# A change to a kernel

A Trainium2 kernel in raw Bass. Each change is traced through the code before it is run; then its result is given, and at the end why.

## The inputs

From the reference program:

~~~python
kernel_name = 'mk_adj_resnorm_d4_adj_r2_69b877'
~~~

The reference program's inputs, by name, type and shape:

~~~text
x: float32 [16, 512, 128]
adj: float32 [16, 512, 512]
L0_gnn_W: float32 [7, 144, 128]
L0_gnn_W_edges: float32 [7, 16]
L0_gnn_b: float32 [512, 128]
L1_gnn_bn1_gamma: float32 [128]
L1_gnn_bn1_beta: float32 [128]
L1_gnn_bn1_mean: float32 [128]
L1_gnn_bn1_var: float32 [128]
L1_gnn_w1: float32 [128, 128]
L1_gnn_b1: float32 [128]
L1_gnn_bn2_gamma: float32 [128]
L1_gnn_bn2_beta: float32 [128]
L1_gnn_bn2_mean: float32 [128]
L1_gnn_bn2_var: float32 [128]
L1_gnn_w2: float32 [128, 128]
L1_gnn_b2: float32 [128]
L1_gnn_w_skip: float32 [128, 128]
L1_gnn_b_skip: float32 [128]
L2_gnn_eps: float32 [1]
L2_gnn_W1: float32 [128, 256]
L2_gnn_b1: float32 [256]
L2_gnn_W2: float32 [256, 128]
L2_gnn_b2: float32 [128]
L3_gnn_w_se: float32 [3, 128]
L3_gnn_b_se: float32 [3]
L3_gnn_conv1_w: float32 [128, 128, 1]
L3_gnn_bn1_g: float32 [128]
L3_gnn_bn1_b: float32 [128]
L3_gnn_bn1_m: float32 [128]
L3_gnn_bn1_v: float32 [128]
L3_gnn_conv2_w: float32 [128, 128, 17]
L3_gnn_bn2_g: float32 [128]
L3_gnn_bn2_b: float32 [128]
L3_gnn_bn2_m: float32 [128]
L3_gnn_bn2_v: float32 [128]
L3_gnn_w_msg: float32 [128, 128]
L3_gnn_b_msg: float32 [128]
L3_gnn_w_ih: float32 [384, 256]
L3_gnn_b_ih: float32 [384]
L3_gnn_w_hh: float32 [384, 128]
L3_gnn_b_hh: float32 [384]
~~~

## The kernel

This version passes the check below. Parts that the changes do not touch are left out, as marked.

~~~python
from contextlib import ExitStack
import numpy as np
import concourse.bass as bass
from concourse import mybir
F32 = mybir.dt.float32
F16 = mybir.dt.float16
BF16 = mybir.dt.bfloat16
I32 = mybir.dt.int32
ALU = mybir.AluOpType
ACT = mybir.ActivationFunctionType
AX_X = mybir.AxisListType.X
P = 128
B, N, C = 16, 512, 128
T = N // P
NREL = 7
REL = 16
TAPS, PAD = 17, 8
SX = 16.0
SW = 256.0
SE = 1024.0
DOWN = 1.0 / SW
LRELU = 0.3
# ... lines 23 to 29 stand in the diff
for _n, _w in (("rel", NREL * C), ("gcn1", 2 * C), ("gcn2", C), ("gin1", 2 * C), ("gin2", 2 * C),
               ("conv1", C), ("conv2", TAPS * C), ("msg", C), ("se", 4), ("ih_conv", 3 * C),
               ("ih_nmp", 3 * C), ("hh", 3 * C), ("eye", C)):
# ... lines 33 to 58 stand in the diff
def adj_resnorm(nc, x, xT, adj, adjT, weights, edge_w, edge_f, bias_rows, vecs, gin_b2, rel_b, ident, masks,
                bn_eps, out):
    ctx = ExitStack()
    with ctx:
        def sb(name, shape, dt=F32):
            return ctx.enter_context(nc.sbuf_tensor(name, shape, dt))
        def sem(name):
            return ctx.enter_context(nc.semaphore(name))
        shared = sb("shared", [P, 11 * N])
        w_raw = shared[:, 0:NW]
        w_hi = sb("w_hi", [P, NW], F16)
# ... lines 70 to 83 stand in the diff
        bn_shift = sb("bn_shift", [P, 4])
        bn_tmp = sb("bn_tmp", [P, 4])
# ... lines 86 to 90 left out
        gin_b2_sb = sb("gin_b2_sb", [P, C])
        rel_b_sb = sb("rel_b_sb", [P, T, C])
# ... lines 93 to 105 stand in the diff
        a_in = sb("a_in", [P, T, N])
        at_in = sb("at_in", [P, T, N])
        x_in = sb("x_in", [P, T, C])
        xT_in = sb("xT_in", [P, N])
        a_hi, a_lo = sb("a_hi", [P, T, N], F16), sb("a_lo", [P, T, N], F16)
        at_hi, at_lo = sb("at_hi", [P, T, N], F16), sb("at_lo", [P, T, N], F16)
        bt_hi, bt_lo = sb("bt_hi", [P, T, N], F16), sb("bt_lo", [P, T, N], F16)
# ... lines 113 to 121 stand in the diff
        rel_max = sb("rel_max", [P, T, C])
        y1, y2, y3 = (sb(f"y{k}", [P, T, C]) for k in (1, 2, 3))
# ... lines 124 to 132 left out
        x2_hi, x2_lo = sb("x2_hi", [P, T, C], F16), sb("x2_lo", [P, T, C], F16)
        x2_bias = sb("x2_bias", [P, T, C])
        agg_hi, agg_lo = sb("agg_hi", [P, N], F16), sb("agg_lo", [P, N], F16)
# ... lines 136 to 141 stand in the diff
        feat_rest = sb("feat_rest", [P, T, 4])
        feat_sq = sb("feat_sq", [P, T, 3])
# ... lines 144 to 150 left out
        msg, g1 = (shared[:, k * N:(k + 1) * N].rearrange("p (t c) -> p t c", t=T) for k in (9, 10))
# ... lines 152 to 159 left out
        msg_hi, msg_lo = sb("msg_hi", [P, T, C], F16), sb("msg_lo", [P, T, C], F16)
        h1_hi, h1_lo = sb("h1_hi", [P, N + 2 * PAD], F16), sb("h1_lo", [P, N + 2 * PAD], F16)
# ... lines 162 to 170 stand in the diff
        pb = ctx.enter_context(nc.psum_tensor("pb", [P, 2, N], F32))
        pc = ctx.enter_context(nc.psum_tensor("pc", [P, 2, N], F32))
        dist_bank = [pc[:, 0], pb[:, 0], pc[:, 0], pb[:, 0]]
# ... lines 174 to 180 stand in the diff
            ax_psum ax_hi_done ax_lo_done atx_psum atx_hi_done atx_lo_done y1_done
            x1_done x1_hi_done x1_lo_done p1_psum p1_hi_done p1_lo_done
# ... lines 183 to 208 left out
        dve_step = sem("dve_step")
# ... lines 210 to 214 left out
        class Counts:
            def __init__(self, eng, i):
# ... lines 217 to 222 left out
                else:
                    at = {k: eng.snap(i + k) for k in range(-3, 3)}
                    for value in at.values():
                        eng.to_reg(value)
                    self.has_in = self.has_a = self.has_b = self.has_c = self.has_d = True
# ... lines 228 to 235 stand in the diff
            for i in range(B - 1, B + 3):
                iteration(i)
# ... lines 238 to 247 stand in the diff
                    g = i + 1
                    if c.again_in:
                        sp.wait_ge(s["a_lo_done"], c.prev_in)
                    sp.dma_start(a_in[:], adj[g].rearrange("(t p) m -> p t m", p=P)).then_inc(s["a_loaded"], 16)
                    if c.again_in:
                        sp.wait_ge(s["x_lo_done"], c.prev_in)
                        sp.wait_ge(s["xT_lo_done"], c.prev_in)
                        sp.wait_ge(s["x_bias_done"], c.prev_in)
                    sp.dma_start(x_in[:], x[g].rearrange("(t p) c -> p t c", p=P)).then_inc(s["x_loaded"], 16)
                    sp.dma_start(xT_in[:], xT[g]).then_inc(s["x_loaded"], 16)
                    if c.again_in:
                        sp.wait_ge(s["at_lo_done"], c.prev_in)
                    sp.dma_start(at_in[:], adjT[g].rearrange("(t p) m -> p t m", p=P)).then_inc(s["at_loaded"], 16)
                if c.has_b:
                    if c.again_b:
                        sp.wait_ge(kern_done[T - 1], c.prev_b)
                    else:
                        sp.wait_ge(s["ranks_done"], 1)
                    sp.dma_start(at_keep[:], adjT[i - 1].rearrange("(t p) m -> p t m", p=P))\
                        .then_inc(s["at_kept"], 16)
# ... lines 268 to 289 stand in the diff
                return ins.then_inc(pool_step, 1)
            def lo_part(dst, src, hi):
                return nc.gpsimd.tensor_tensor(dst, src, hi, ALU.subtract)
# ... lines 293 to 315 left out
            def iteration(i):
# ... lines 317 to 349 left out
                if c.has_b:
                    pool.wait_ge(s["x2_done"], c.n_b)
                    nc.gpsimd.tensor_tensor(x2_bias[:], x2[:], gin_b2_sb[:].unsqueeze(1).to_broadcast([P, T, C]),
                                            ALU.add).then_inc(s["x2_bias_done"], 1)
                if c.has_in:
# ... lines 355 to 357 left out
                    nc.gpsimd.tensor_tensor(x_bias[:], x_in[:], rel_b_sb[:], ALU.add).then_inc(s["x_bias_done"], 1)
# ... lines 359 to 364 left out
                if c.has_b:
                    pool.wait_ge(seed_done[2], c.n_b)
                    newton_steps(2, SX).then_inc(norm_done[2], 1)
                if steps[0]:
# ... lines 369 to 385 stand in the diff
                    ins = nc.scalar.activation(dst[:, t], src[:, t], ACT.Identity, scale=rstd[k][:, t:t + 1],
                                               bias=shift[k][:, t:t + 1])
# ... lines 388 to 394 left out
            def kernel_hi(t, c):
                act.wait_ge(kern_done[t], c.n_c)
                hi_from(kern_hi[:, t], kern[:, t], 1.0).then_inc(kern_hi_done[t], 1)
            def iteration(i):
# ... lines 399 to 408 left out
                if c.has_a:
                    act.wait_ge(s["ax_psum"], c.n_a)
                    hi_from(ax_hi[:], pa[:, 0]).then_inc(s["ax_hi_done"], 1)
                if c.has_c:
                    act.wait_ge(s["x3T_psum"], c.n_c)
                    hi_from(x3T[:], pb[:, 0], 1.0).then_inc(s["x3T_done"], 1)
                    hi_from(x3T_hi[:], pb[:, 0], 1.0).then_inc(s["x3T_hi_done"], 1)
                if c.has_a:
# ... lines 417 to 423 stand in the diff
                        .then_inc(s["h1_done"], 1)
                    act.wait_ge(s["h1_done"], c.n_c)
                    hi_from(h1_hi[:, PAD:PAD + N], h1, 1.0).then_inc(s["h1_hi_done"], 1)
# ... lines 427 to 431 left out
                if c.has_b:
                    act.wait_ge(s["p2_psum"], c.n_b)
                    hi_from(p2_hi[:], pb[:, 0]).then_inc(s["p2_hi_done"], 1)
                if c.has_in:
                    adjacency(a_in, a_hi, 0, range(2, T)).then_inc(s["a_hi_done"], 1)
                if c.has_c:
                    act.wait_ge(s["featT_psum"], c.n_c)
                    hi_from(left_rows[:], pc[:, 0].bitcast(BF16)[0:KD, 0:N], 1.0).then_inc(s["left_done"], 1)
# ... lines 440 to 470 left out
                if c.has_c:
                    kernel_hi(2, c)
                    act.wait_ge(s["msg_done"], c.n_c)
                    hi_from(msg_hi[:], msg, 1.0).then_inc(s["msg_hi_done"], 1)
                if c.has_a:
# ... lines 476 to 478 left out
                    hi_from(x1_hi[:], x1[:], 1.0).then_inc(s["x1_hi_done"], 1)
                if c.has_c:
# ... lines 481 to 483 left out
                    hi_from(x3_true[:], x3[:], 1.0 / SX).then_inc(s["x3_true_done"], 1)
                if c.has_b:
                    act.wait_ge(s["agg_psum"], c.n_b)
                    hi_from(agg_hi[:], pb[:, 0]).then_inc(s["agg_hi_done"], 1)
                if c.has_a:
                    act.wait_ge(s["p1_psum"], c.n_a)
                    hi_from(p1_hi[:], pa[:, 2]).then_inc(s["p1_hi_done"], 1)
                if c.has_in:
# ... lines 492 to 498 stand in the diff
                        nc.scalar.activation(hid[:, k], pb[:, 1 - k], ACT.Relu, scale=DOWN, bias=gin_b1[:, k:k + 1])\
                            .then_inc(hid_done[k], 1)
                    for k in range(2):
                        act.wait_ge(hid_done[k], c.n_b)
                        hi_from(hid_hi[:, k], hid[:, k], 1.0).then_inc(hid_hi_done[k], 1)
                if c.has_c:
                    act.wait_ge(s["conv_sum_done"], c.n_c)
                    nc.scalar.activation(xc, conv_sum, ACT.Relu, bias=conv2_shift[:]).then_inc(s["xc_done"], 1)
                    act.wait_ge(s["xc_done"], c.n_c)
                    hi_from(xc_hi[:], xc, 1.0).then_inc(s["xc_hi_done"], 1)
                if c.has_a:
                    for k in range(2):
                        bank = pa[:, k].rearrange("p (t h c) -> p t h c", t=2, h=2)
                        act.wait_ge(gcn1_psum[k], c.n_a)
                        nc.scalar.activation(relu_part[:, 2 * k:2 * k + 2], bank[:, :, 0], ACT.Relu,
                                             scale=(1.0 - LRELU) * DOWN).then_inc(relu1_done[k], 1)
                    act.wait_ge(s["g1_done"], c.n_a)
                    hi_from(g1_hi[:], g1, 1.0).then_inc(s["g1_hi_done"], 1)
                if c.has_c:
                    act.wait_ge(s["nmp_psum"], c.n_c)
                    hi_from(nmp_hi[:], pc[:, 0], 1.0 / SE).then_inc(s["nmp_hi_done"], 1)
# ... lines 520 to 522 left out
                if c.has_b:
                    act.wait_ge(norm_done[2], c.n_b)
# ... lines 525 to 531 stand in the diff
            steps = [0]
            def step(ins):
                steps[0] += 1
                ins.then_inc(dve_step, 1)
                return steps[0]
            def rsqrt(dst, src, tmp, gain):
                step(v.tensor_scalar(dst.bitcast(I32), src.bitcast(I32), -0.5, RSQRT_SEED, ALU.mult, ALU.add))
                for k in range(3):
                    dve.wait_ge(dve_step, steps[0])
                    step(v.scalar_tensor_tensor(out=tmp, in0=dst, scalar=-0.5, in1=dst, op0=ALU.mult, op1=ALU.mult))
                    dve.wait_ge(dve_step, steps[0])
                    step(v.tensor_tensor(tmp, tmp, src, ALU.mult))
                    dve.wait_ge(dve_step, steps[0])
                    step(v.scalar_tensor_tensor(out=dst, in0=tmp, scalar=1.5, in1=dst, op0=ALU.add, op1=ALU.mult))
# ... lines 546 to 552 stand in the diff
            dve.wait_ge(dve_step, steps[0])
            rsqrt(bn_scale[:], bn_shift[:], bn_tmp[:], 1.0)
            dve.wait_ge(dve_step, steps[0])
            step(v.tensor_tensor(bn_scale[:], bn_scale[:], vec[:, VEC_GAMMA:VEC_GAMMA + 4], ALU.mult))
            dve.wait_ge(dve_step, steps[0])
            step(v.tensor_tensor(bn_tmp[:], bn_scale[:], vec[:, VEC_MEAN:VEC_MEAN + 4], ALU.mult))
            dve.wait_ge(dve_step, steps[0])
# ... lines 560 to 586 stand in the diff
                                            scalar=mask_sb[0:rows, mask_lo:mask_lo + 1], in1=dst,
                                            op0=ALU.mult, op1=ALU.add))
            def split_rows(width):
                dve.wait_ge(dve_step, steps[0])
                step(v.tensor_scalar(rows_hi[:, 0:width], rows_f[:, 0:width], SW, None, ALU.mult))
                dve.wait_ge(dve_step, steps[0])
# ... lines 593 to 645 stand in the diff
            def norm_stats(k, src, src_scale):
                for t in range(T):
                    step(v.bn_stats(stats[k][:, t], src[:, t]))
                dve.wait_ge(dve_step, steps[0])
                for t in range(T):
                    step(v.bn_aggr(mean_var[k][:, t], stats[k][:, t]))
                dve.wait_ge(dve_step, steps[0])
# ... lines 653 to 655 left out
                dve.wait_ge(dve_step, halved)
                return v.tensor_scalar(rstd[k][:].bitcast(I32), half_var[k][:].bitcast(I32), -0.5, HALF_SEED,
# ... lines 658 to 663 stand in the diff
                    seven = pa[:, f:f + 2].rearrange("p b n -> p (b n)")[:, 0:NREL * C]
                    dve.wait_ge(rel_psum[t], c.n_a)
# ... lines 666 to 673 left out
                def gru(t):
# ... lines 675 to 677 left out
                    dve.wait_ge(dve_step, steps[0])
# ... lines 679 to 738 left out
                if c.has_b:
                    dve.wait_ge(s["relu2_done"], c.n_b)
                    v.scalar_tensor_tensor(out=gcn2_out[:], in0=tiles(pb[:, 1]), scalar=LRELU * DOWN,
                                           in1=relu_part[:], op0=ALU.mult, op1=ALU.add).then_inc(s["gcn2_done"], 1)
# ... lines 743 to 746 left out
                if c.has_b:
                    dve.wait_ge(s["y2_done"], c.n_b)
                    norm_stats(1, y2, SX).then_inc(seed_done[1], 1)
# ... lines 750 to 753 left out
                if c.has_a:
                    dve.wait_ge(s["x_bias_done"], c.n_a)
                    dve.wait_ge(rel_read[T - 1], c.n_a)
                    v.scalar_tensor_tensor(out=y1[:], in0=rel_max[:], scalar=1.0 / (SX * SW), in1=x_bias[:],
                                           op0=ALU.mult, op1=ALU.add).then_inc(s["y1_done"], 1)
                    dve.wait_ge(s["y1_done"], c.n_a)
                    norm_stats(0, y1, 1.0).then_inc(seed_done[0], 1)
                if c.has_c:
                    kernel_tile(2)
                    kernel_tile(3)
                if c.has_in:
                    dve.wait_ge(s["x_hi_done"], c.n_in)
                    lo_from(x_lo[:], x_in[:], x_hi[:], SX).then_inc(s["x_lo_done"], 1)
                if c.has_b:
                    dve.wait_ge(s["x2_hi_done"], c.n_b)
                    v.tensor_tensor(x2_lo[:], x2[:], x2_hi[:], ALU.subtract).then_inc(s["x2_lo_done"], 1)
                if c.has_in:
                    dve.wait_ge(s["a_hi_done"], c.n_in)
                    lo_from(a_lo[:], a_in[:], a_hi[:], SW).then_inc(s["a_lo_done"], 1)
                    dve.wait_ge(s["xT_hi_done"], c.n_in)
                    lo_from(xT_lo[:], xT_in[:], xT_hi[:], SX).then_inc(s["xT_lo_done"], 1)
                if c.has_a:
                    dve.wait_ge(s["x1_hi_done"], c.n_a)
                    v.tensor_tensor(x1_lo[:], x1[:], x1_hi[:], ALU.subtract).then_inc(s["x1_lo_done"], 1)
                if c.has_b:
                    dve.wait_ge(s["agg_hi_done"], c.n_b)
                    lo_from(agg_lo[:], pb[:, 0], agg_hi[:]).then_inc(s["agg_lo_done"], 1)
                if c.has_a:
# ... lines 782 to 784 left out
                    step(v.tensor_copy(bt_lo[:], at_lo[:]))
                    v.tensor_copy(sum_rows_b[:], sum_rows[:]).then_inc(s["bt_done"], 1)
# ... lines 787 to 793 stand in the diff
                    dve.wait_ge(s["at_hi_done"], c.n_in)
                    hi_cols = step(v.tensor_scalar(cols[:, :, 0], scaled, SX / SW, None, ALU.mult))
                    lo_from(at_lo[:], at_in[:], at_hi[:], SW).then_inc(s["at_lo_done"], 1)
                    dve.wait_ge(dve_step, hi_cols)
                    v.scalar_tensor_tensor(out=cols[:, :, 1], in0=scaled, scalar=SX / SW, in1=cols[:, :, 0],
                                           op0=ALU.mult, op1=ALU.subtract).then_inc(s["sum_cols_done"], 1)
                if c.has_c:
                    dve.wait_ge(s["conv2_psum"], c.n_c)
                    v.scalar_tensor_tensor(out=conv_sum, in0=pc[:, 1], scalar=conv2_scale[:], in1=x3T[:],
                                           op0=ALU.mult, op1=ALU.add).then_inc(s["conv_sum_done"], 1)
# ... lines 804 to 824 left out
                if c.has_c:
                    dve.wait_ge(s["nmp_hi_done"], c.n_c)
                    lo_from(nmp_lo[:], pc[:, 0], nmp_hi[:], 1.0 / SE).then_inc(s["nmp_lo_done"], 1)
                if c.has_b:
                    dve.wait_ge(s["x2_bias_done"], c.n_b)
                    dve.wait_ge(s["gin_psum"], c.n_b)
                    v.scalar_tensor_tensor(out=y3[:], in0=tiles(pb[:, 1]), scalar=DOWN, in1=x2_bias[:],
                                           op0=ALU.mult, op1=ALU.add).then_inc(s["y3_done"], 1)
                    dve.wait_ge(s["y3_done"], c.n_b)
                    norm_stats(2, y3, SX).then_inc(seed_done[2], 1)
                if c.has_c:
                    for t in range(T):
                        gru(t)
                if steps[0]:
# ... lines 839 to 845 stand in the diff
                (lh, ll), (rh, rl) = left, right
                nc.tensor.matmul(dst, lh, rh, start=start, stop=False, skip_group_check=skip)
# ... lines 848 to 852 left out
                                   start=(t == 0), stop=stop and t == T - 1)
                return last
# ... lines 855 to 873 stand in the diff
                    pe.wait_ge(s["at_lo_done"], c.n_a)
# ... lines 875 to 877 left out
                    over_nodes(pa[:, 0], (x_hi, x_lo), AT).then_inc(s["ax_psum"], 1)
# ... lines 879 to 887 stand in the diff
                    if t == 0:
                        pe.wait_ge(s["sum_rows_done"], c.n_a)
                        pe.wait_ge(s["xT_lo_done"], c.n_a)
# ... lines 891 to 896 stand in the diff
                    nc.tensor.matmul(pa[:, f + 1, 0:3 * C], sum_rows[:], rank_rel[:, t, 4 * C:], start=True,
# ... lines 898 to 900 left out
                def gcn_p1():
                    pe.wait_ge(s["x1_lo_done"], c.n_a)
                    over_nodes(pa[:, 2], (x1_hi, x1_lo), AT).then_inc(s["p1_psum"], 1)
                def gcn_first():
# ... lines 905 to 916 stand in the diff
                    over_nodes(pb[:, 0], (g1_hi, g1_lo), BT).then_inc(s["p2_psum"], 1)
                def gcn_second():
                    pe.wait_ge(s["p2_lo_done"], c.n_b)
                    if c.has_c:
# ... lines 921 to 927 stand in the diff
                    pe.wait_ge(s["x2_lo_done"], c.n_b)
# ... lines 929 to 1020 left out
                present = {"a": c.has_a, "b": c.has_b, "c": c.has_c}
# ... lines 1022 to 1028 stand in the diff
    from concourse import mybir as _mybir
    from concourse.bass_utils import run_bass_kernel_spmd as _run
# ... lines 1031 to 1041 left out
    weights = _np.ascontiguousarray(_np.concatenate(pieces, axis=1))
    bias = _np.concatenate([a["L1_gnn_b1"], a["L1_gnn_b_skip"], a["L1_gnn_b2"], a["L3_gnn_b_ih"][ih_order],
                            a["L3_gnn_b_hh"], a["L3_gnn_b_msg"], a["L3_gnn_b_se"], _np.zeros(1, _np.float32)])
    norms = ["L1_gnn_bn1_", "L1_gnn_bn2_", "L3_gnn_bn1_", "L3_gnn_bn2_"]
    vecs = [a[p + (q if "L1" in p else q[0])] for q in ("var", "gamma", "beta", "mean") for p in norms]
    vecs += [a["L2_gnn_b1"][:C], a["L2_gnn_b1"][C:], _np.broadcast_to(a["L2_gnn_eps"], (C,))]
    arrays = {
        "x": a["x"],
        "xT": _np.ascontiguousarray(a["x"].transpose(0, 2, 1)),
        "adj": a["adj"],
# ... lines 1052 to 1059 stand in the diff
        "ident": _np.eye(P, dtype=_np.float32),
        "masks": row_masks(),
# ... lines 1062 to 1073 left out
~~~

## The check

Each version is built for the chip and then run in the instruction-level simulator with its race detector on. The run must end, and the outputs must be finite and agree with the reference within bounds. A version can fail by a data race, a semaphore race, a deadlock, NaN or inf, wrong values, a read of memory that it has not written, or a refusal by the build. The simulator fills memory that was never written with NaN and refuses most reads of bytes that still belong to an earlier tile.

## Change 1, to the kernel above

~~~diff
--- before.py
+++ after.py
@@ -23,7 +23,7 @@
 LN_EPS = 1e-5
 RSQRT_SEED = 1597463007.0
 HALF_SEED = RSQRT_SEED - 2 ** 22
-NROW = 2 * 4 * T + 2
+QUAD, ROW_AT, COL_AT, ONE_AT = 32, 0, 16, 20
 BLOCKS = [0, 1, 3, 4, 2, 5, 6]
 WCOLS = {}
 _at = 0
@@ -33,26 +33,29 @@
     WCOLS[_n] = (_at, _at + _w)
     _at += _w
 NW = _at
+NFRONT = WCOLS["gcn2"][1]
 BCOLS = {"gcn1": (0, 2 * C), "gcn2": (2 * C, 3 * C), "ih": (3 * C, 6 * C), "hh": (6 * C, 9 * C),
          "msg": (9 * C, 10 * C), "se": (10 * C, 10 * C + 4)}
 NB = 10 * C + 4
 VEC_VAR, VEC_GAMMA, VEC_BETA, VEC_MEAN, VEC_B1, VEC_EPS = 0, 4, 8, 12, 16, 18
 NV = 19
-MASK_HI_ROW, MASK_LO_ROW, MASK_HI_COL, MASK_LO_COL = 0, T, 2 * T, 3 * T
-MASK_HI_ONE, MASK_LO_ONE, MASK_ROW, MASK_ONE, MASK_FIRST, MASK_SECOND = range(4 * T, 4 * T + 6)
-NM = 4 * T + 6
+(MASK_HI_ROW, MASK_LO_ROW, MASK_HI_COL, MASK_LO_COL, MASK_HI_ONE, MASK_LO_ONE, MASK_ROW, MASK_ONE, MASK_HI_BOTH,
+ MASK_LO_BOTH, MASK_FIRST, MASK_SECOND) = range(12)
+NM = 12
 KD = 36
 KD_RIGHT = 64
 def row_masks():
-    m = np.zeros((NROW, NM), np.float32)
+    m = np.zeros((P, NM), np.float32)
     for t in range(T):
         for j in range(4):
-            m[4 * t + j, (MASK_LO_ROW if j % 2 else MASK_HI_ROW) + t] = 1.0
-            m[4 * T + 4 * t + j, (MASK_LO_COL if j % 2 else MASK_HI_COL) + t] = 1.0
-    m[NROW - 2, MASK_HI_ONE] = 1.0
-    m[NROW - 1, MASK_LO_ONE] = 1.0
-    m[0:4 * T, MASK_ROW] = 1.0
-    m[NROW - 2:, MASK_ONE] = 1.0
+            m[QUAD * t + ROW_AT + j, MASK_LO_ROW if j % 2 else MASK_HI_ROW] = 1.0
+            m[QUAD * t + COL_AT + j, MASK_LO_COL if j % 2 else MASK_HI_COL] = 1.0
+        m[QUAD * t + ONE_AT, MASK_HI_ONE] = 1.0
+        m[QUAD * t + ONE_AT + 1, MASK_LO_ONE] = 1.0
+    m[:, MASK_ROW] = m[:, MASK_HI_ROW] + m[:, MASK_LO_ROW]
+    m[:, MASK_ONE] = m[:, MASK_HI_ONE] + m[:, MASK_LO_ONE]
+    m[:, MASK_HI_BOTH] = m[:, MASK_HI_ROW] + m[:, MASK_HI_ONE]
+    m[:, MASK_LO_BOTH] = m[:, MASK_LO_ROW] + m[:, MASK_LO_ONE]
     m[0, MASK_FIRST] = 1.0
     m[1, MASK_SECOND] = 1.0
     return m
@@ -70,14 +73,12 @@
         w_lo = sb("w_lo", [P, NW], F16)
         at_keep = sb("at_keep", [P, T, N])
         setup_view = at_keep[:].rearrange("p t n -> p (t n)")
-        rows_f = setup_view[0:NROW, 0:NREL * C]
-        rows_b = setup_view[0:NROW, NREL * C:NREL * C + 4 * C]
-        edge_f_sb = setup_view[0:REL, (NREL + 4) * C:(NREL + 4) * C + NREL * NROW]\
-            .rearrange("p (r k) -> p r k", r=NREL)
+        rows_f = setup_view[:, 0:NREL * C]
+        rows_b = setup_view[:, NREL * C:NREL * C + 3 * C]
         hid = sb("hid", [P, 2, N])
         edge_w_sb = hid[0:REL].rearrange("p k n -> p (k n)")[:, 0:NREL * C].rearrange("p (r c) -> p r c", r=NREL)
         gru_sums = sb("gru_sums", [P, 3, T * C])
-        bias_sb = gru_sums[0:NROW].rearrange("p k n -> p (k n)")[:, 0:NB]
+        bias_sb = gru_sums[:].rearrange("p k n -> p (k n)")[:, 0:NB]
         vec = sb("vec", [P, NV])
         bn_eps_sb = sb("bn_eps_sb", [P, 4])
         bn_scale = sb("bn_scale", [P, 4])
@@ -93,13 +94,11 @@
         ident_f = sb("ident_f", [P, P])
         ident_h = sb("ident_h", [P, P], F16)
         ident_b = sb("ident_b", [P, P], BF16)
-        mask_sb = sb("mask_sb", [NROW, NM])
-        shift_bc = sb("shift_bc", [P, 2, NROW])
+        mask_sb = sb("mask_sb", [P, NM])
         kern_hi, kern_lo = sb("kern_hi", [P, T, N], F16), sb("kern_lo", [P, T, N], F16)
-        rows_hi, rows_lo = (k[0:NROW].rearrange("p t n -> p (t n)")[:, 0:NREL * C] for k in (kern_hi, kern_lo))
-        rank_rel = sb("rank_rel", [NROW, T, NREL * C], F16)
-        rank_gcn1 = sb("rank_gcn1", [NROW, T, 2 * C], F16)
-        rank_gcn2 = sb("rank_gcn2", [NROW, T, C], F16)
+        rows_hi, rows_lo = (k[:].rearrange("p t n -> p (t n)")[:, 0:NREL * C] for k in (kern_hi, kern_lo))
+        rank_rel = sb("rank_rel", [P, T, NREL * C], F16)
+        rank_gcn = sb("rank_gcn", [P, T, 3 * C], F16)
         rank_gru = sb("rank_gru", [2, 4 * C], F16)
         rank_msg = sb("rank_msg", [2, C + 4], F16)
         ones2 = sb("ones2", [2, P], F16)
@@ -113,9 +112,9 @@
         x_hi, x_lo = sb("x_hi", [P, T, C], F16), sb("x_lo", [P, T, C], F16)
         xT_hi, xT_lo = sb("xT_hi", [P, N], F16), sb("xT_lo", [P, N], F16)
         sums = sb("sums", [P, 2 * T])
-        sum_cols = sb("sum_cols", [P, NROW], F16)
-        sum_rows = sb("sum_rows", [NROW, P], F16)
-        sum_rows_b = sb("sum_rows_b", [NROW, P], F16)
+        sum_cols = sb("sum_cols", [P, P], F16)
+        sum_rows = sb("sum_rows", [P, P], F16)
+        sum_rows_b = sb("sum_rows_b", [P, P], F16)
         x_bias = sb("x_bias", [P, T, C])
         ax_hi, ax_lo = sb("ax_hi", [P, N], F16), sb("ax_lo", [P, N], F16)
         atx_hi, atx_lo = sb("atx_hi", [P, N], F16), sb("atx_lo", [P, N], F16)
@@ -136,6 +135,7 @@
         hid_hi, hid_lo = sb("hid_hi", [P, 2, N], F16), sb("hid_lo", [P, 2, N], F16)
         x3 = sb("x3", [P, T, C])
         x3_true = sb("x3_true", [P, T, C])
+        rank_all = x3_true[:].rearrange("p t c -> p (t c)").bitcast(F16)[:, 0:NREL * C]
         x3T = sb("x3T", [P, N])
         x3T_hi, x3T_lo = sb("x3T_hi", [P, N], F16), sb("x3T_lo", [P, N], F16)
         feat = sb("feat", [P, T, 4])
@@ -162,9 +162,11 @@
         nmp_hi, nmp_lo = sb("nmp_hi", [P, N], F16), sb("nmp_lo", [P, N], F16)
         xc_hi, xc_lo = sb("xc_hi", [P, N], F16), sb("xc_lo", [P, N], F16)
         gates = sb("gates", [P, T, 2 * C])
+        edge_f_sb = gates[0:REL].rearrange("p t c -> p (t c)")[:, 0:NREL * P].rearrange("p (r k) -> p r k", r=NREL)
         reset_n = sb("reset_n", [P, 2, C])
         n_pre = sb("n_pre", [P, 2, C])
         cand = sb("cand", [P, T, C])
+        shift_bc = cand[:].rearrange("p t c -> p (t c)")[:, 0:2 * P].rearrange("p (k q) -> p k q", k=2)
         x_minus, x_plus, y4 = (gru_sums[:, k].rearrange("p (t c) -> p t c", t=T) for k in range(3))
         result = sb("result", [P, T, C])
         pa = ctx.enter_context(nc.psum_tensor("pa", [P, 4, N], F32))
@@ -174,7 +176,8 @@
         gru_bank = [pc[:, 0], pc[:, 1], pc[:, 0], pc[:, 1]]
         def tiles(bank):
             return bank.rearrange("p (t c) -> p t c", t=T)
-        names = """consts consts_set vectors_done weights_folded w_hi_done w_lo_done rank_psum ranks_done
+        names = """vecs_loaded edges_loaded w_front_loaded biases_loaded w_back_loaded
+            consts_set vectors_done weights_folded w_hi_done w_lo_done rank_psum ranks_done
             a_loaded at_loaded x_loaded stored
             a_hi_done a_lo_done at_hi_done at_lo_done x_hi_done x_lo_done xT_hi_done xT_lo_done x_bias_done
             sum_cols_done sum_psum sum_rows_done
@@ -228,8 +231,11 @@
                     self.again_in = self.again_a = self.again_b = self.again_c = self.again_d = True
                 self.n_in, self.n_a, self.n_b, self.n_c, self.n_d = (at[k] for k in (2, 1, 0, -1, -2))
                 self.prev_in, self.prev_a, self.prev_b, self.prev_c, self.prev_d = (at[k] for k in (1, 0, -1, -2, -3))
-        def run(eng, iteration):
-            for i in range(-1, 4):
+        def run(iteration, eng, setup=None):
+            iteration(-1)
+            if setup is not None:
+                setup()
+            for i in range(4):
                 iteration(i)
             with eng.Fori(4, B - 1) as i:
                 iteration(i)
@@ -238,10 +244,16 @@
         block = ctx.enter_context(nc.Block())
         @block.sync
         def _(sp):
-            for dst, src in ((w_raw, weights), (vec[:], vecs), (bn_eps_sb[:], bn_eps), (ident_f[:], ident),
-                             (edge_w_sb, edge_w), (edge_f_sb, edge_f), (bias_sb, bias_rows),
-                             (gin_b2_sb[:], gin_b2), (rel_b_sb[:], rel_b), (mask_sb[:], masks)):
-                sp.dma_start(dst, src).then_inc(s["consts"], 16)
+            for dst, src in ((vec[:], vecs), (bn_eps_sb[:], bn_eps), (mask_sb[:], masks), (ident_f[:], ident)):
+                sp.dma_start(dst, src).then_inc(s["vecs_loaded"], 16)
+            sp.dma_start(edge_w_sb, edge_w).then_inc(s["edges_loaded"], 16)
+            sp.dma_start(edge_f_sb, edge_f).then_inc(s["edges_loaded"], 16)
+            def load_weights():
+                sp.dma_start(w_raw[:, 0:NFRONT], weights[:, 0:NFRONT]).then_inc(s["w_front_loaded"], 16)
+                sp.dma_start(bias_sb, bias_rows).then_inc(s["biases_loaded"], 16)
+                sp.dma_start(rel_b_sb[:], rel_b).then_inc(s["biases_loaded"], 16)
+                sp.dma_start(gin_b2_sb[:], gin_b2).then_inc(s["biases_loaded"], 16)
+                sp.dma_start(w_raw[:, NFRONT:], weights[:, NFRONT:]).then_inc(s["w_back_loaded"], 16)
             def iteration(i):
                 c = Counts(sp, i)
                 if c.has_in:
@@ -268,22 +280,24 @@
                 if c.has_d:
                     sp.wait_ge(s["result_done"], c.n_d)
                     sp.dma_start(out[i - 3].rearrange("(t p) c -> p t c", p=P), result[:]).then_inc(s["stored"], 16)
-            run(sp, iteration)
+            run(iteration, sp, load_weights)
             sp.wait_ge(s["stored"], 16 * B)
-        NCONST = 10 * 16
         @block.gpsimd
         def _(pool):
-            pool.wait_ge(s["consts"], NCONST)
             nc.gpsimd.memset(feat_cols[:], 0.0).then_inc(s["consts_set"], 1)
-            nc.gpsimd.tensor_copy(ident_h[:], ident_f[:]).then_inc(s["consts_set"], 1)
-            nc.gpsimd.tensor_copy(ident_b[:], ident_f[:]).then_inc(s["consts_set"], 1)
             nc.gpsimd.memset(ones2[:], SX).then_inc(s["consts_set"], 1)
             nc.gpsimd.memset(h1_hi[:], 0.0).then_inc(s["consts_set"], 1)
             nc.gpsimd.memset(h1_lo[:], 0.0).then_inc(s["consts_set"], 1)
             nc.gpsimd.memset(sum_cols[:], SX).then_inc(s["consts_set"], 1)
+            nc.gpsimd.memset(rank_rel[:], 0.0).then_inc(s["consts_set"], 1)
+            nc.gpsimd.memset(rank_gcn[:], 0.0).then_inc(s["consts_set"], 1)
             pool.wait_ge(s["consts_set"], 7)
             left_ones = feat_cols[:, :, 0:KD].rearrange("p t (a b d) -> p t a b d", a=3, b=3)
             nc.gpsimd.memset(left_ones[:, :, 0, :, 3], 1.0).then_inc(s["consts_set"], 1)
+            pool.wait_ge(s["vecs_loaded"], 4 * 16)
+            nc.gpsimd.tensor_copy(ident_h[:], ident_f[:]).then_inc(s["consts_set"], 1)
+            nc.gpsimd.tensor_copy(ident_b[:], ident_f[:]).then_inc(s["consts_set"], 1)
+            pool.wait_ge(s["biases_loaded"], 3 * 16)
             steps = [0]
             def step(ins):
                 steps[0] += 1
@@ -369,17 +383,22 @@
                     pool.wait_ge(pool_step, steps[0])
                     pool.sem_clear(pool_step)
                     steps[0] = 0
-            run(pool, iteration)
+            run(iteration, pool)
         @block.scalar
         def _(act):
-            act.wait_ge(s["weights_folded"], 1)
-            nc.scalar.activation(w_hi[:], w_raw, ACT.Copy, scale=SW).then_inc(s["w_hi_done"], 1)
+            def weights_hi():
+                act.wait_ge(s["weights_folded"], 1)
+                nc.scalar.activation(w_hi[:, 0:NFRONT], w_raw[:, 0:NFRONT], ACT.Copy, scale=SW)\
+                    .then_inc(s["w_hi_done"], 1)
+                act.wait_ge(s["weights_folded"], 2)
+                nc.scalar.activation(w_hi[:, NFRONT:], w_raw[:, NFRONT:], ACT.Copy, scale=SW)\
+                    .then_inc(s["w_hi_done"], 1)
             def hi_from(dst, src, scale=DOWN):
                 return nc.scalar.activation(dst, src, ACT.Copy, scale=scale)
-            def adjacency(src, hi, first, node_tiles):
+            def adjacency(src, hi, way, node_tiles):
                 for t in node_tiles:
                     ins = nc.scalar.activation(hi[:, t], src[:, t], ACT.Copy, scale=SW,
-                                               accum_out=sums[:, first + t:first + t + 1])
+                                               accum_out=sums[:, 2 * t + way:2 * t + way + 1])
                 return ins
             def normalize(k, src, dst):
                 for t in range(T):
@@ -417,7 +436,7 @@
                     act.wait_ge(s["atx_psum"], c.n_a)
                     hi_from(atx_hi[:], pa[:, 1]).then_inc(s["atx_hi_done"], 1)
                     act.wait_ge(s["sum_psum"], c.n_a)
-                    hi_from(sum_rows[:], pa[:, 2].bitcast(F16)[0:NROW, 0:P], 1.0).then_inc(s["sum_rows_done"], 1)
+                    hi_from(sum_rows[:], pa[:, 2].bitcast(F16)[:, 0:P], 1.0).then_inc(s["sum_rows_done"], 1)
                 if c.has_c:
                     act.wait_ge(s["conv1_psum"], c.n_c)
                     nc.scalar.activation(h1, pc[:, 0], ACT.Relu, scale=conv1_scale[:], bias=conv1_shift[:])\
@@ -492,7 +511,7 @@
                     if c.again_in:
                         act.wait_ge(s["bt_done"], c.prev_in)
                     act.wait_ge(s["at_loaded"], loaded)
-                    adjacency(at_in, at_hi, T, range(T)).then_inc(s["at_hi_done"], 1)
+                    adjacency(at_in, at_hi, 1, range(T)).then_inc(s["at_hi_done"], 1)
                 if c.has_b:
                     for k in range(2):
                         act.wait_ge(hid_psum[k], c.n_b)
@@ -525,7 +544,7 @@
                     normalize(2, y3, x3).then_inc(s["x3_done"], 1)
                 if c.has_c:
                     gru(3)
-            run(act, iteration)
+            run(iteration, act, weights_hi)
         @block.vector
         def _(dve):
             v = nc.vector
@@ -546,7 +565,7 @@
                 if gain != 1.0:
                     dve.wait_ge(dve_step, steps[0])
                     step(v.tensor_scalar(dst, dst, gain, None, ALU.mult))
-            dve.wait_ge(s["consts"], NCONST)
+            dve.wait_ge(s["vecs_loaded"], 4 * 16)
             step(v.tensor_tensor(bn_tmp[:], vec[:, VEC_VAR:VEC_VAR + 4], bn_eps_sb[:], ALU.add))
             dve.wait_ge(dve_step, steps[0])
             step(v.tensor_copy(bn_shift[:], bn_tmp[:]))
@@ -560,27 +579,16 @@
             step(v.tensor_tensor(bn_shift[:], vec[:, VEC_BETA:VEC_BETA + 4], bn_tmp[:], ALU.subtract))
             dve.wait_ge(dve_step, steps[0])
             for k in range(2):
-                step(v.tensor_copy(shift_bc[:, k], bn_shift[:, k:k + 1].to_broadcast([P, NROW])))
+                step(v.tensor_copy(shift_bc[:, k], bn_shift[:, k:k + 1].to_broadcast([P, P])))
             dve.wait_ge(dve_step, steps[0])
-            dve_count_vectors = steps[0]
             step(v.tensor_scalar(conv1_scale[:], bn_scale[:, 2:3], DOWN, None, ALU.mult))
             step(v.tensor_scalar(conv2_scale[:], bn_scale[:, 3:4], DOWN, None, ALU.mult))
             step(v.tensor_scalar(conv1_shift[:], bn_shift[:, 2:3], SX, None, ALU.mult))
             step(v.tensor_scalar(conv2_shift[:], bn_shift[:, 3:4], SX, None, ALU.mult))
             step(v.tensor_scalar(gin_b1[:], vec[:, VEC_B1:VEC_B1 + 2], SX, None, ALU.mult))
-            step(v.tensor_scalar(gin_b2_sb[:], gin_b2_sb[:], SX, None, ALU.mult))
             v.tensor_copy(bn_tmp[:, 0:1], bn_shift[:, 0:1]).then_inc(s["vectors_done"], 1)
-            step(v.tensor_scalar(bn_tmp[:, 1:2], vec[:, VEC_EPS:VEC_EPS + 1], 1.0, None, ALU.add))
-            dve.wait_ge(dve_step, steps[0])
-            a, b = WCOLS["eye"]
-            step(v.tensor_scalar(w_raw[:, a:b], ident_f[:], bn_tmp[:, 1:2], None, ALU.mult))
-            dve.wait_ge(s["rank_psum"], 1)
-            a, b = WCOLS["gcn1"]
-            step(v.tensor_scalar(w_raw[:, a:b], w_raw[:, a:b], bn_scale[:, 0:1], None, ALU.mult))
-            a, b = WCOLS["gcn2"]
-            v.tensor_scalar(w_raw[:, a:b], w_raw[:, a:b], bn_scale[:, 1:2], None, ALU.mult)\
-                .then_inc(s["weights_folded"], 1)
-            def place(dst, cols, mask_hi, mask_lo, rows):
+            dve.wait_ge(s["consts_set"], 8)
+            def place(dst, cols, mask_hi, mask_lo, rows=P):
                 step(v.tensor_scalar(dst, rows_hi[0:rows, cols], mask_sb[0:rows, mask_hi:mask_hi + 1], None, ALU.mult))
                 dve.wait_ge(dve_step, steps[0])
                 step(v.scalar_tensor_tensor(out=dst, in0=rows_lo[0:rows, cols],
@@ -593,53 +601,66 @@
                 step(v.scalar_tensor_tensor(out=rows_lo[:, 0:width], in0=rows_f[:, 0:width], scalar=SW,
                                             in1=rows_hi[:, 0:width], op0=ALU.mult, op1=ALU.subtract))
                 dve.wait_ge(dve_step, steps[0])
-            def both(mask):
-                return mask_sb[:, mask:mask + 1]
-            step(v.tensor_copy(rows_f[:, 0:N], pa[0:NROW, 0]))
-            step(v.tensor_copy(rows_f[:, N:NREL * C], pa[0:NROW, 1, 0:NREL * C - N]))
-            split_rows(NREL * C)
-            for t in range(T):
-                place(rank_rel[:, t, 0:2 * C], slice(0, 2 * C), MASK_HI_ROW + t, MASK_LO_ROW + t, NROW)
-                place(rank_rel[:, t, 2 * C:4 * C], slice(2 * C, 4 * C), MASK_HI_COL + t, MASK_LO_COL + t, NROW)
-                place(rank_rel[:, t, 4 * C:], slice(4 * C, NREL * C), MASK_HI_ONE, MASK_LO_ONE, NROW)
-            dve.wait_ge(dve_step, steps[0])
-            step(v.tensor_scalar(rows_b[:, 0:3 * C], bias_sb[:, 0:3 * C], both(MASK_ONE), None, ALU.mult))
-            dve.wait_ge(dve_step, steps[0])
-            step(v.scalar_tensor_tensor(out=rows_f[:, 0:3 * C], in0=pa[0:NROW, 2, 0:3 * C], scalar=both(MASK_ROW),
-                                        in1=rows_b[:, 0:3 * C], op0=ALU.mult, op1=ALU.add))
-            split_rows(3 * C)
-            step(v.tensor_tensor(rows_b[:, 0:T], mask_sb[:, MASK_HI_ROW:MASK_HI_ROW + T],
-                                 both(MASK_HI_ONE).to_broadcast([NROW, T]), ALU.add))
-            step(v.tensor_tensor(rows_b[:, T:2 * T], mask_sb[:, MASK_LO_ROW:MASK_LO_ROW + T],
-                                 both(MASK_LO_ONE).to_broadcast([NROW, T]), ALU.add))
-            dve.wait_ge(dve_step, steps[0])
-            for t in range(T):
-                for dst, lo_c, hi_c in ((rank_gcn1, 0, 2 * C), (rank_gcn2, 2 * C, 3 * C)):
-                    step(v.tensor_scalar(dst[:, t], rows_hi[:, lo_c:hi_c], rows_b[:, t:t + 1], None, ALU.mult))
-                    dve.wait_ge(dve_step, steps[0])
-                    step(v.scalar_tensor_tensor(out=dst[:, t], in0=rows_lo[:, lo_c:hi_c],
-                                                scalar=rows_b[:, T + t:T + t + 1], in1=dst[:, t],
-                                                op0=ALU.mult, op1=ALU.add))
-            dve.wait_ge(dve_step, steps[0])
-            ih, hh = BCOLS["ih"][0], BCOLS["hh"][0]
-            step(v.tensor_copy(rows_f[:, 0:C], bias_sb[:, ih:ih + C]))
-            step(v.tensor_tensor(rows_f[:, C:3 * C], bias_sb[:, ih + C:ih + 3 * C], bias_sb[:, hh:hh + 2 * C], ALU.add))
-            step(v.tensor_copy(rows_f[:, 3 * C:4 * C], bias_sb[:, hh + 2 * C:hh + 3 * C]))
-            step(v.tensor_copy(rows_f[:, 4 * C:5 * C + 4], bias_sb[:, BCOLS["msg"][0]:BCOLS["se"][1]]))
-            split_rows(5 * C + 4)
-            place(rank_gru[:], slice(0, 4 * C), MASK_FIRST, MASK_SECOND, 2)
-            place(rank_msg[:], slice(4 * C, 5 * C + 4), MASK_FIRST, MASK_SECOND, 2)
-            dve.wait_ge(dve_step, steps[0])
-            v.tensor_copy(bn_tmp[:, 0:1], bn_shift[:, 0:1]).then_inc(s["ranks_done"], 1)
-            dve.wait_ge(s["w_hi_done"], 1)
-            v.scalar_tensor_tensor(out=w_lo[:], in0=w_raw, scalar=SW, in1=w_hi[:], op0=ALU.mult,
-                                   op1=ALU.subtract).then_inc(s["w_lo_done"], 1)
-            dve.wait_ge(s["w_lo_done"], 1)
-            dve.wait_ge(s["ranks_done"], 1)
-            dve.wait_ge(s["consts_set"], 8)
-            dve.wait_ge(dve_step, steps[0])
-            v.sem_clear(dve_step)
-            steps[0] = 0
+            def mask(k):
+                return mask_sb[:, k:k + 1]
+            def to_own_partitions(dst, width):
+                dve.wait_ge(dve_step, steps[0])
+                for t in range(T):
+                    own = slice(QUAD * t, QUAD * (t + 1))
+                    step(v.tensor_copy(dst[own, t], rank_all[own, 0:width]))
+                dve.wait_ge(dve_step, steps[0])
+            def prepare_weights():
+                dve.wait_ge(s["rank_psum"], 1)
+                a, b = WCOLS["gcn1"]
+                step(v.tensor_scalar(w_raw[:, a:b], w_raw[:, a:b], bn_scale[:, 0:1], None, ALU.mult))
+                a, b = WCOLS["gcn2"]
+                v.tensor_scalar(w_raw[:, a:b], w_raw[:, a:b], bn_scale[:, 1:2], None, ALU.mult)\
+                    .then_inc(s["weights_folded"], 1)
+                step(v.tensor_copy(rows_f[:, 0:N], pc[:, 0]))
+                step(v.tensor_copy(rows_f[:, N:NREL * C], pc[:, 1, 0:NREL * C - N]))
+                split_rows(NREL * C)
+                place(rank_all[:, 0:2 * C], slice(0, 2 * C), MASK_HI_ROW, MASK_LO_ROW)
+                place(rank_all[:, 2 * C:4 * C], slice(2 * C, 4 * C), MASK_HI_COL, MASK_LO_COL)
+                place(rank_all[:, 4 * C:], slice(4 * C, NREL * C), MASK_HI_ONE, MASK_LO_ONE)
+                to_own_partitions(rank_rel, NREL * C)
+                dve.wait_ge(s["w_hi_done"], 1)
+                step(v.scalar_tensor_tensor(out=w_lo[:, 0:NFRONT], in0=w_raw[:, 0:NFRONT], scalar=SW,
+                                            in1=w_hi[:, 0:NFRONT], op0=ALU.mult, op1=ALU.subtract))
+                dve.wait_ge(s["biases_loaded"], 3 * 16)
+                step(v.tensor_scalar(gin_b2_sb[:], gin_b2_sb[:], SX, None, ALU.mult))
+                step(v.tensor_scalar(rows_b[:], bias_sb[:, 0:3 * C], mask(MASK_ONE), None, ALU.mult))
+                dve.wait_ge(dve_step, steps[0])
+                step(v.scalar_tensor_tensor(out=rows_f[:, 0:3 * C], in0=pb[:, 0, 0:3 * C], scalar=mask(MASK_ROW),
+                                            in1=rows_b[:], op0=ALU.mult, op1=ALU.add))
+                split_rows(3 * C)
+                place(rank_all[:, 0:3 * C], slice(0, 3 * C), MASK_HI_BOTH, MASK_LO_BOTH)
+                to_own_partitions(rank_gcn, 3 * C)
+                dve.wait_ge(dve_step, steps[0])
+                v.tensor_copy(bn_tmp[:, 1:2], bn_shift[:, 0:1]).then_inc(s["ranks_done"], 1)
+                ih, hh = BCOLS["ih"][0], BCOLS["hh"][0]
+                step(v.tensor_copy(rows_f[:, 0:C], bias_sb[:, ih:ih + C]))
+                step(v.tensor_tensor(rows_f[:, C:3 * C], bias_sb[:, ih + C:ih + 3 * C], bias_sb[:, hh:hh + 2 * C],
+                                     ALU.add))
+                step(v.tensor_copy(rows_f[:, 3 * C:4 * C], bias_sb[:, hh + 2 * C:hh + 3 * C]))
+                step(v.tensor_copy(rows_f[:, 4 * C:5 * C + 4], bias_sb[:, BCOLS["msg"][0]:BCOLS["se"][1]]))
+                split_rows(5 * C + 4)
+                place(rank_gru[:], slice(0, 4 * C), MASK_FIRST, MASK_SECOND, 2)
+                place(rank_msg[:], slice(4 * C, 5 * C + 4), MASK_FIRST, MASK_SECOND, 2)
+                dve.wait_ge(dve_step, steps[0])
+                v.tensor_copy(bn_tmp[:, 2:3], bn_shift[:, 0:1]).then_inc(s["ranks_done"], 1)
+                dve.wait_ge(s["w_back_loaded"], 16)
+                step(v.tensor_scalar(bn_tmp[:, 3:4], vec[:, VEC_EPS:VEC_EPS + 1], 1.0, None, ALU.add))
+                dve.wait_ge(dve_step, steps[0])
+                a, b = WCOLS["eye"]
+                v.tensor_scalar(w_raw[:, a:b], ident_f[:], bn_tmp[:, 3:4], None, ALU.mult)\
+                    .then_inc(s["weights_folded"], 1)
+            def weights_lo():
+                dve.wait_ge(s["w_hi_done"], 2)
+                step(v.scalar_tensor_tensor(out=w_lo[:, NFRONT:], in0=w_raw[:, NFRONT:], scalar=SW,
+                                            in1=w_hi[:, NFRONT:], op0=ALU.mult, op1=ALU.subtract))
+                dve.wait_ge(dve_step, steps[0])
+                dve.wait_ge(s["consts_set"], 10)
+                v.tensor_copy(bn_tmp[:, 0:1], bn_shift[:, 0:1]).then_inc(s["w_lo_done"], 1)
             def lo_from(dst, src, hi, scale=DOWN):
                 return v.scalar_tensor_tensor(out=dst, in0=src, scalar=scale, in1=hi, op0=ALU.mult,
                                               op1=ALU.subtract)
@@ -658,6 +679,8 @@
                                        ALU.mult, ALU.add)
             def iteration(i):
                 c = Counts(dve, i)
+                if c.has_b and not c.again_b:
+                    weights_lo()
                 kept = 16 * c.n_c if isinstance(i, int) else dve.snap(i * 16 - 16)
                 def relation_max(t):
                     f = 2 if t % 2 == 0 else 0
@@ -787,7 +810,8 @@
                     dve.wait_ge(s["p1_hi_done"], c.n_a)
                     lo_from(p1_lo[:], pa[:, 2], p1_hi[:]).then_inc(s["p1_lo_done"], 1)
                 if c.has_in:
-                    cols = sum_cols[:, 0:8 * T].rearrange("p (g k j) -> p g k j", g=2 * T, k=2)
+                    cols = sum_cols[:].rearrange("p (g q) -> p g q", q=COL_AT)[:, :, 0:4]\
+                        .rearrange("p g (k j) -> p g k j", k=2)
                     scaled = sums[:].unsqueeze(2).to_broadcast([P, 2 * T, 2])
                     if c.again_in:
                         dve.wait_ge(s["sum_psum"], c.prev_in)
@@ -839,7 +863,7 @@
                     dve.wait_ge(dve_step, steps[0])
                     v.sem_clear(dve_step)
                     steps[0] = 0
-            run(dve, iteration)
+            run(iteration, dve, prepare_weights)
         @block.tensor
         def _(pe):
             def product(dst, left, right, start, stop, skip=False):
@@ -855,19 +879,17 @@
             def nodes(pair, t):
                 return pair[0][:, t * P:(t + 1) * P], pair[1][:, t * P:(t + 1) * P]
             A, AT, BT = (a_hi, a_lo), (at_hi, at_lo), (bt_hi, bt_lo)
-            pe.wait_ge(s["consts"], NCONST)
+            pe.wait_ge(s["edges_loaded"], 2 * 16)
             for r in range(NREL):
-                nc.tensor.matmul(pa[0:NROW, r // 4, (r % 4) * C:(r % 4 + 1) * C], edge_f_sb[:, r],
+                nc.tensor.matmul(pc[:, r // 4, (r % 4) * C:(r % 4 + 1) * C], edge_f_sb[:, r],
                                  edge_w_sb[:, r], start=True, stop=True)
             pe.wait_ge(s["vectors_done"], 1)
+            pe.wait_ge(s["w_front_loaded"], 16)
             a, b = WCOLS["gcn1"]
-            nc.tensor.matmul(pa[0:NROW, 2, 0:2 * C], shift_bc[:, 0], w_raw[:, a:b], start=True, stop=True)
+            nc.tensor.matmul(pb[:, 0, 0:2 * C], shift_bc[:, 0], w_raw[:, a:b], start=True, stop=True)
             a, b = WCOLS["gcn2"]
-            nc.tensor.matmul(pa[0:NROW, 2, 2 * C:3 * C], shift_bc[:, 1], w_raw[:, a:b], start=True, stop=True)\
+            nc.tensor.matmul(pb[:, 0, 2 * C:3 * C], shift_bc[:, 1], w_raw[:, a:b], start=True, stop=True)\
                 .then_inc(s["rank_psum"], 1)
-            pe.wait_ge(s["w_lo_done"], 1)
-            pe.wait_ge(s["ranks_done"], 1)
-            pe.wait_ge(s["consts_set"], 8)
             def iteration(i):
                 c = Counts(pe, i)
                 def adjacency_x():
@@ -879,9 +901,9 @@
                 def adjacencyT_x():
                     pe.wait_ge(s["a_lo_done"], c.n_a)
                     over_nodes(pa[:, 1], (x_hi, x_lo), A).then_inc(s["atx_psum"], 1)
-                    pe.wait_ge(s["consts_set"], 8)
+                    pe.wait_ge(s["consts_set"], 10)
                     pe.wait_ge(s["sum_cols_done"], c.n_a)
-                    nc.tensor.transpose(pa[:, 2].bitcast(F16)[0:NROW, 0:P], sum_cols[:], ident_h[:])\
+                    nc.tensor.transpose(pa[:, 2].bitcast(F16)[:, 0:P], sum_cols[:], ident_h[:])\
                         .then_inc(s["sum_psum"], 1)
                 def relations(t):
                     f = 2 if t % 2 == 0 else 0
@@ -891,6 +913,9 @@
                         pe.wait_ge(s["atx_lo_done"], c.n_a)
                     if t >= 2:
                         pe.wait_ge(rel_read[t - 2], c.n_a)
+                    if t == 0 and not c.again_a:
+                        pe.wait_ge(s["w_hi_done"], 1)
+                        pe.wait_ge(s["ranks_done"], 1)
                     nc.tensor.matmul(pa[:, f], sum_rows[:], rank_rel[:, t, 0:4 * C], start=True, stop=False)
                     product(pa[:, f, 0:2 * C], nodes((ax_hi, ax_lo), t), W("rel", 0, 2 * C), False, False)
                     product(pa[:, f, 2 * C:4 * C], nodes((atx_hi, atx_lo), t), W("rel", 2 * C, 2 * C), False, True)
@@ -905,12 +930,14 @@
                     pe.wait_ge(s["p1_lo_done"], c.n_a)
                     for t in range(T):
                         dst = pa[:, t // 2, (t % 2) * 2 * C:(t % 2 + 1) * 2 * C]
-                        nc.tensor.matmul(dst, sum_rows[:], rank_gcn1[:, t], start=True, stop=False)
+                        nc.tensor.matmul(dst, sum_rows[:], rank_gcn[:, t, 0:2 * C], start=True, stop=False)
                         last = product(dst, nodes((p1_hi, p1_lo), t), W("gcn1"), False, True)
                         if t % 2:
                             last.then_inc(gcn1_psum[t // 2], 1)
                 def gcn_p2():
                     pe.wait_ge(s["g1_lo_done"], c.n_b)
+                    if not c.again_b:
+                        pe.wait_ge(s["w_lo_done"], 1)
                     pe.wait_ge(s["bt_done"], c.n_b)
                     if c.has_c:
                         pe.wait_ge(s["x3T_hi_done"], c.n_c)
@@ -921,7 +948,7 @@
                         pe.wait_ge(s["feat_read"], c.n_c)
                     for t in range(T):
                         dst = tiles(pb[:, 1])[:, t]
-                        nc.tensor.matmul(dst, sum_rows_b[:], rank_gcn2[:, t], start=True, stop=False)
+                        nc.tensor.matmul(dst, sum_rows_b[:], rank_gcn[:, t, 2 * C:], start=True, stop=False)
                         last = product(dst, nodes((p2_hi, p2_lo), t), W("gcn2"), False, True)
                     last.then_inc(s["gcn2_psum"], 1)
                 def gin_aggregate():
@@ -1022,7 +1049,7 @@
                 for step_name, stage, *args in order:
                     if present[step_name]:
                         stage(*args)
-            run(pe, iteration)
+            run(iteration, pe)
 def kernel(**inputs):
     import numpy as _np
     import concourse.bacc as _bacc
@@ -1052,8 +1079,8 @@
         "adjT": _np.ascontiguousarray(a["adj"].transpose(0, 2, 1)),
         "weights": weights,
         "edge_w": _np.ascontiguousarray(w_rel[BLOCKS, C:].transpose(1, 0, 2)),
-        "edge_f": _np.ascontiguousarray(_np.broadcast_to(a["L0_gnn_W_edges"][BLOCKS].T[:, :, None], (REL, NREL, NROW))),
-        "bias_rows": _np.ascontiguousarray(_np.broadcast_to(bias, (NROW, NB))),
+        "edge_f": _np.ascontiguousarray(_np.broadcast_to(a["L0_gnn_W_edges"][BLOCKS].T[:, :, None], (REL, NREL, P))),
+        "bias_rows": _np.ascontiguousarray(_np.broadcast_to(bias, (P, NB))),
         "vecs": _np.ascontiguousarray(_np.stack(vecs, axis=1)),
         "gin_b2": _np.ascontiguousarray(_np.broadcast_to(a["L2_gnn_b2"], (P, C))),
         "rel_b": _np.ascontiguousarray(a["L0_gnn_b"].reshape(T, P, C).transpose(1, 0, 2)),
~~~

### Trace

1. The diff in order.
   - Constants: `NROW` goes; `QUAD, ROW_AT, COL_AT, ONE_AT` and `NFRONT = WCOLS["gcn2"][1]` arrive; masks become [128, 12].
   - Buffers: `rows_f`, `rows_b` stay in `at_keep`; `edge_f_sb` moves to `gates`, `shift_bc` to `cand`, `rank_all` to `x3_true`; `rank_*` and `sum_*` span 128 partitions.
   - Semaphores: `consts` becomes `vecs_loaded`, `edges_loaded`, `w_front_loaded`, `biases_loaded`, `w_back_loaded`.
   - `run`: iteration(-1), then setup, then 0 to 3.
   - SP: split loads. Pool: new memsets, `consts_set` to 10. ACT: `weights_hi` in two parts; the `sums` index changes.
   - DVE: `prepare_weights` after iteration -1, `weights_lo` at the first stage b; `cols` view.
   - PE: setup matmuls into `pc` and `pb[:, 0]`; waits inside the stages.
   - Host: shapes of `edge_f` and `bias_rows`.

2. Do masks, `cols` and `sums` agree? `sum_cols` [128, 128] viewed with q=16 has g = 0..7, with first columns 0, 16, 32, ..., 112. Row tile t sits at 32t, column tile at 32t+16. ACT writes `sums[2 * t + way]`, so g = 2t + way, which matches. `MASK_HI_ROW` is j even, and `cols[:, :, 0]` with j in {0, 1} and `cols[:, :, 1]` keeps the old (g k j) view. The ones stay at 32t+20 and 32t+21. `rank_rel[:, t]` is nonzero only on partitions 32t..32t+31, so the 128-row contraction picks tile t. Layout is consistent.

3. Are rank copies legal and ordered? Slices start at 0, 32, 64, 96 on both sides, one SBUF input each. Unwritten partitions are zeroed by Pool before `consts_set` reaches 7; DVE waits for 8. The fp16 transpose is 128 by 128 into 256 bytes of a bank. Closed.

4. `consts_set`: seven memsets, `wait_ge(..., 7)`, `left_ones` makes 8, two ident copies make 10. DVE at 8 needs only memsets already behind the wait at 7. The transpose waits for 10. Closed.

5. Can the new order deadlock? SP's iteration(-1) has no `again` waits, so it issues loads and then `load_weights`. Pool waits for 48 on `biases_loaded`, which SP supplies. PE setup waits on edges, `vectors_done` and front weights, then gives `rank_psum`. DVE folds the front, `weights_folded`=1; ACT gives `w_hi_done`=1; DVE proceeds, loads of the back arrive, `weights_folded`=2; ACT gives 2. No cycle.

6. Does the `at_keep` load overrun setup rows? SP waits `s["ranks_done"], 1`, but after the first increment DVE still writes `rows_f` for `rank_gru`, and `rows_f` is in `at_keep`. At i=1 SP first passes `sp.wait_ge(s["a_lo_done"], c.prev_in)` with prev_in = 2. The second `a_lo_done` comes from DVE iteration 0, after all of `prepare_weights`. The stream order of SP's waits closes the race.

7. PSUM: setup writes `pc` and `pb[:, 0]`, read by DVE after `rank_psum`. PE iteration 0 uses `pa`. In iteration 1 `gcn_p2` waits for `w_lo_done`, later than those reads. `ranks_done`≥1 follows the `dve_step` wait that includes the front `w_lo` and `rank_gcn`, so stage a has its weights. Closed.

8. `dve_step`: the vector setup steps carry into iteration -1, whose end waits for the whole count and clears. `prepare_weights` starts at 0. Closed. Space: three fp16 buffers grow by 188 bytes each, while masks, `shift_bc` and a combined rank buffer shrink or cost the same. No growth of note.

9. How long must `w_raw` live? `w_raw = shared[:, 0:NW]`. With C=128 the offsets are: rel 7C, gcn1 to 9C, gcn2 to 10C (`NFRONT` = 1280), gin1 12C, gin2 14C, conv1 15C, conv2 32C, msg 33C, se +4, ih_conv to 36C+4, ih_nmp to 39C+4 = 4996, hh to 42C+4 = 5380, eye to NW = 5508. `msg, g1` are `shared` slices k = 9 and 10, so g1 occupies 5120..5631. It covers hh columns 5120..5379 and all of eye, 5380..5507.

10. When is the back half last read? ACT reads it for `w_hi` before ACT iteration 0. DVE reads it in `weights_lo`, called under `c.has_b and not c.again_b`. Graph i-1 is stage b (`adjT[i - 1]`, n_b = i), so the call is at i=1.

11. When is g1 first written? ACT iteration 0 runs `act.wait_ge(s["g1_done"], c.n_a)`, n_a = 1, then `hi_from(g1_hi[:], g1, 1.0)`. The writer's line is left out. Could it be a DVE instruction of the next iteration? In ACT's order the `nmp_hi` write follows this wait, and DVE waits for `nmp_hi_done` in the same iteration, so a g1 written one DVE iteration later would block both in the steady state. A DVE writer therefore runs in DVE iteration 0, before the `weights_lo` of iteration 1. If Pool wrote it, no printed line would hold g1 back until `weights_lo`.

12. Was this covered before? The old setup computed all of `w_lo` and waited for `w_lo_done` before any iteration, and PE waited for it too. Of the weights, the new stage a waits only for the front ones, in `relations` at t == 0, so stage a of graph 0 runs fully while the back `w_lo` is outstanding.

13. Effect: for columns 5120..5507, `w_lo` = 256·g1 − `w_hi`. The pair then sums to 256·g1 in place of 256·w, so parts of the GRU's hidden weights and the whole (1+eps) identity are graph 0's activations. This persists for all 16 graphs. `w_lo` is fp16; |256·g1| above 65504 would overflow to inf, but the size of g1 depends on inputs not visible. The bytes are written, so no NaN fill is read, and with DVE as writer program order keeps it from being a race.

14. Weighing: the other moved accesses close. The overwrite of `w_raw` by g1 occurs on every schedule if DVE writes g1. The forecast is finite wrong values, with overflow second and a reported race third should another engine write g1.

Verdict before the run: it gives wrong values (chance of passing: 6 in 100).

### Result

The version failed with a data race.

~~~text
RaceCondition: Single-core race (core 0)
READ(shared) without proper synchronization with prior op WRITE(shared) which is DVE instruction #101, but this READ is only synchronized with DVE instructions through #98.
Prior Instruction I-1850 : DVE TensorScalarPtr wait:S[relu1_done0]>=1 out=[dt.float32@shared_set+5120:[[5632, 128], [1, 256]]] in=[dt.float32@pa_set:[[2048, 128], [256, 2], [1, 128]], 0.001171875, dt.float32@relu_part_set:[[512, 128], [1, 256]]] op0=AluOpType.mult reverse0=False op1=AluOpType.add reverse1=False apply_transpose=False is_tensor_scalar_addr=False is_scalar_tensor_tensor=True is_tensor_tensor_scan=False negate_second_output=False 
Current Instruction I-1858 : DVE TensorScalarPtr wait:S[w_hi_done]>=2 out=[dt.float16@w_lo_set+1280:[[5508, 128], [1, 4228]]] in=[dt.float32@shared_set+1280:[[5632, 128], [1, 4228]], 256, dt.float16@w_hi_set+1280:[[5508, 128], [1, 4228]]] op0=AluOpType.mult reverse0=False op1=AluOpType.subtract reverse1=False apply_transpose=False is_tensor_scalar_addr=False is_scalar_tensor_tensor=True is_tensor_tensor_scan=False negate_second_output=False  update:S[dve_step]++1
~~~

## Trying a fix

Steps 9 to 13 found this fault. I-1850, DVE #101, writes g1 at shared_set+5120; I-1858 is the back `w_lo` of `weights_lo`, reading 1280 to 5507, synchronized only through #98. The read must finish before iteration 0, so `prepare_weights` has to end with it.

~~~diff
--- before.py
+++ after.py
@@ -655,4 +655,5 @@
                 v.tensor_scalar(w_raw[:, a:b], ident_f[:], bn_tmp[:, 3:4], None, ALU.mult)\
                     .then_inc(s["weights_folded"], 1)
+                weights_lo()
             def weights_lo():
                 dve.wait_ge(s["w_hi_done"], 2)
@@ -680,6 +681,4 @@
             def iteration(i):
                 c = Counts(dve, i)
-                if c.has_b and not c.again_b:
-                    weights_lo()
                 kept = 16 * c.n_c if isinstance(i, int) else dve.snap(i * 16 - 16)
                 def relation_max(t):
~~~

The back read of `w_raw` now completes, by its `dve_step` wait, before any DVE instruction of iteration 0. ACT reaches `w_hi_done` 2 before its own iteration 0, and Pool reaches `consts_set` 10 without DVE, so no cycle arises. The one added step is cleared with iteration 0's count. Split loads and stage waits stay. The risk is a second fault in later iterations, hidden by the early stop. Chance of passing: 85 in 100.

The patched version passed the check.

The run confirms that the early `w_lo` read cures the fault; the patched version was not run on a chip. It adds more order than needed. "The read must finish before iteration 0" is false: as far as the printed lines show, it need only finish before `g1` is first written, so a place after `norm_stats(0, y1, 1.0)` should also do. Some users of the other slices of `shared` stand in left-out lines. The split loads stay.

## Why change 1 failed

A read needs synchronization with an earlier write, on the same engine too; the message applies this rule, and the Trainium skill's VectorE page says that AWS's compiler treats a same-engine read after a write as needing a semaphore. Before the change, all of `w_lo` was computed and `w_lo_done` waited for ahead of every iteration. A chip would be harmed too (not run): even an ordered late read makes `w_lo` from activations.

The trace in hindsight. Steps 9 to 12 found the overlap and the late read; the try's "Steps 9 to 13 found this fault" counts one step too many, since step 13 denied the race. Step 13 went wrong with "program order keeps it from being a race", and step 14 reserved a race for "another engine". The kernel's own habit shows otherwise: `dve.wait_ge(s["y1_done"], c.n_a)` stands between a DVE write and the DVE read of `y1`. In `weights_lo` the only wait before the read is on `w_hi_done`, set by ACT's setup, and the end-of-iteration wait counts `dve_step`. The wrong values of step 13 are a real consequence of the same fault, but the race is reported first; the patched version has neither.

Step 8 also miscounts. Only `sum_cols` grows per partition among the three, from 34 to 128 fp16 elements, 188 bytes. `sum_rows` and `sum_rows_b` gain partitions and keep 128 elements each. Step 1 says too much with "`rank_*`": `rank_gru` and `rank_msg` stay on 2 partitions.

To carry over. When setup work on an aliased buffer moves into the pipeline, place its last read before the alias's first write. Where a read follows a write of the same bytes on the same engine, as here on DVE, look for a semaphore wait between them, since queue order does not count as one.
